# A change to a kernel

A Trainium2 kernel in Tile for eight cores. Each change is traced through the code before it is run; then its result is given, and at the end why.

## The inputs

From the reference program:

~~~python
kernel_name = 'mk_seq_preln_d1_jaxref_r8_476f52'
_drawn_inputs = setup_float32
def setup_float32(seed: int=0):
    np.random.seed(seed)
    _w = jnp.asarray
    def _L0_attn_setup():
        import jax, jax.numpy as jnp
        import numpy as np
        D_MODEL = 256
        GN_EPS = 1e-05
        key = jax.random.key(0)
        ks = jax.random.split(key, 6)
        B, T, D = (4, 256, D_MODEL)
        s = 1.0 / np.sqrt(D)
        return {'x': jax.random.normal(ks[0], (B, T, D), dtype=jnp.float32), 'Wr': jax.random.normal(ks[1], (D, D), dtype=jnp.float32) * s, 'Wk': jax.random.normal(ks[2], (D, D), dtype=jnp.float32) * s, 'Wv': jax.random.normal(ks[3], (D, D), dtype=jnp.float32) * s, 'Wo': jax.random.normal(ks[4], (D, D), dtype=jnp.float32) * s, 'decay': jnp.ones((D,), dtype=jnp.float32) * 0.99, 'gn_weight': jnp.ones((D,), dtype=jnp.float32), 'gn_bias': jnp.zeros((D,), dtype=jnp.float32)}
    _L0_attn_in = _L0_attn_setup()
    def _L0_ffn_setup():
        import jax, jax.numpy as jnp
        import numpy as np
        B, S, D, H = (8, 512, 256, 640)
        def ternarize_weight(w):
            abs_mean = jnp.maximum(jnp.mean(jnp.abs(w)), 1e-05)
            thr = 0.7 * abs_mean
            one = jnp.ones((), dtype=w.dtype)
            q = jnp.where(w > thr, one, jnp.where(w < -thr, -one, jnp.zeros((), dtype=w.dtype)))
            return w + jax.lax.stop_gradient(q * abs_mean - w)
        key = jax.random.key(0)
        k1, k2, k3 = jax.random.split(key, 3)
        x = jax.random.normal(k1, (B, S, D), dtype=jnp.float32)
        w_fc = jax.random.normal(k2, (H, D), dtype=jnp.float32) / np.sqrt(D).astype(np.float32)
        w_proj = jax.random.normal(k3, (D, H), dtype=jnp.float32) / np.sqrt(H).astype(np.float32)
        return {'x': x, 'w_fc': w_fc, 'w_proj': w_proj}
    _L0_ffn_in = _L0_ffn_setup()
    _d = {'L0_attn_x': _L0_attn_in['x'], 'L0_attn_Wr': _L0_attn_in['Wr'], 'L0_attn_Wk': _L0_attn_in['Wk'], 'L0_attn_Wv': _L0_attn_in['Wv'], 'L0_attn_Wo': _L0_attn_in['Wo'], 'L0_attn_decay': _L0_attn_in['decay'], 'L0_attn_gn_weight': _L0_attn_in['gn_weight'], 'L0_attn_gn_bias': _L0_attn_in['gn_bias'], 'L0_ffn_w_fc': _L0_ffn_in['w_fc'], 'L0_ffn_w_proj': _L0_ffn_in['w_proj']}
    _x0 = _d['L0_attn_x']
    _d['L0_attn_x'] = jax.random.normal(jax.random.fold_in(jax.random.key(0), 1), (8, 256, 256), dtype=_x0.dtype)
    del _x0
    return _d
def setup_float32(seed=0):
    import zlib
    import numpy as np
    out = dict(_drawn_inputs(seed))
    spreads = {'L0_attn_decay': (0.9900000095367432, 0.2),
     'L0_attn_gn_weight': (1.0, 0.2),
     'L0_attn_gn_bias': (0.0, 0.1)}
    factors = {}
    for name, (base, spread) in spreads.items():
        noise = np.random.default_rng([zlib.crc32(name.encode()), seed]).standard_normal(out[name].shape)
        drawn = base * np.exp(spread * noise) if base else spread * noise
        out[name] = jnp.asarray(drawn.astype(out[name].dtype))
    for name, factor in factors.items():
        out[name] = (out[name] * factor).astype(out[name].dtype)
    return out
def setup_inputs():
    return {k: jnp.asarray(v).astype(jnp.bfloat16) for k, v in setup_float32(0).items()}
~~~

## The kernel

This version passes the check below. Lines that stand in the diff are not repeated here, as marked.

~~~python
from concourse import mybir
from concourse.libnrt import PhysicalAddress, logical_to_physical_core_id
from concourse.masks import make_identity
from concourse.replica_groups import get_dma_mask_from_physical
BF = mybir.dt.bfloat16
F32 = mybir.dt.float32
U16 = mybir.dt.uint16
ACT = mybir.ActivationFunctionType
ALU = mybir.AluOpType
AX = mybir.AxisListType
LN1E10 = 23.025850929940457
LN1E7 = 16.118095550958317
def input_shard_spec():
    ranks = ("core_a", "core_b", "hbm")
    return {
        "L0_attn_x": (ranks, None, None),
        "L0_ffn_w_fc": (ranks, None),
        "L0_ffn_w_proj": (ranks, None),
    }
def route(arm, src_rank):
    root = arm.logical - arm.logical % 8
    src = logical_to_physical_core_id(root + src_rank, arm.node_id_4, trn_type="TRN2")
    dst = logical_to_physical_core_id(root, arm.node_id_4, trn_type="TRN2")
    pa = PhysicalAddress.from_phys(dst, node_id=arm.node_id_4)
    return pa, get_dma_mask_from_physical(src, dst)
def kernel(tc, ins, outs):
    nc = tc.nc
# ... lines 28 to 49 stand in the diff
        everF = S([128, 2, 8, 80], BF, "everF")
        mineP = S([128, 5, 32], BF, "mineP")
# ... lines 52 to 75 stand in the diff
            posb = S([128, 128], BF, "posb")
# ... lines 77 to 94 stand in the diff
            mv1 = S([128, 2, 2], F32, "mv1")
            lv1 = S([128, 2], F32, "lv1")
            rs1 = S([128, 2], F32, "rs1")
            xn = S([128, 2, 256], BF, "xn")
            du = S([128, 2], F32, "du")
# ... lines 100 to 228 stand in the diff
                    for m in range(2):
# ... lines 230 to 395 stand in the diff
~~~

## The check

Each version is built for the chip and then run in the instruction-level simulator with its race detector on. The run must end, and the outputs must be finite and agree with the reference within bounds. A version can fail by a data race, a semaphore race, a deadlock, NaN or inf, wrong values, a read of memory that it has not written, or a refusal by the build. The simulator fills memory that was never written with NaN and refuses most reads of bytes that still belong to an earlier tile. Tile gives a tile its slot at its first write; tiles of one tag take their slots in the order in which the code first writes them, while other ready work may be reordered; a deadlock over slots is found when the kernel is built.

## Change 1, to the kernel above

~~~diff
--- before.py
+++ after.py
@@ -28,22 +28,14 @@
     pid = nc.partition_id()
     out = outs[0]
     V, A, P, T = nc.vector, nc.scalar, nc.gpsimd, nc.tensor
-    with (
-        tc.sbuf_pool(name="sb", bufs=1) as sb,
-        tc.psum_pool(name="ptr", bufs=3) as ptr,
-        tc.psum_pool(name="pmm", bufs=4) as pmm,
-        tc.psum_pool(name="psm", bufs=1) as psm,
-    ):
+    with tc.sbuf_pool(name="sb", bufs=1) as sb, tc.psum_pool(name="ps", bufs=1) as ps:
         def S(shape, dt, name):
             return sb.tile(shape, dt, name=name)
-        def tp(shape, name, dt=BF):
-            return ptr.tile(shape, dt, name=name, tag="tp")
-        def mm(shape, name):
-            return pmm.tile(shape, F32, name=name, tag="mm")
-        def small(shape, name):
-            return psm.tile(shape, F32, name=name, tag="small")
+        def bank(tag, shape, name, dt=F32):
+            return ps.tile(shape, dt, name=name, tag=tag)
         res = [S([128, 256], BF, f"res{n}") for n in range(2)]
-        every = [S([128, 7, 256], BF, f"every{n}") for n in range(2)]
+        groups = ((1, 4), (4, 8))
+        every = [[S([128, b - a, 256], BF, f"every{n}{a}") for a, b in groups] for n in range(2)]
         mineA = S([128, 2], F32, "mineA")
         everA = S([128, 8, 2], F32, "everA")
         mineF = S([128, 2, 80], BF, "mineF")
@@ -52,24 +44,28 @@
         everP = S([128, 8, 5, 32], BF, "everP")
         with (
             tc.manual_schedule(),
-            tc.collective(replica_groups=[list(range(8))], shared_outs=[everA[:], everF[:], everP[:], every[0][:], every[1][:]], sems=5) as cc,
+            tc.collective(
+                replica_groups=[list(range(8))],
+                shared_outs=[everA[:], everF[:], everP[:]] + [e[:] for n in range(2) for e in every[n]],
+                sems=7,
+            ) as cc,
         ):
             def load(name, src, shape, pat, **kw):
                 t = S(shape, BF, name)
                 nc.sync.dma_start(out=t[:], in_=src.rearrange(pat, **kw) if pat else src)
                 return t
             x = load("x", ins["L0_attn_x"][0], [128, 2, 256], "(n p) d -> p n d", p=128)
+            wr = load("wr", ins["L0_attn_Wr"], [128, 2, 256], "(n p) d -> p n d", p=128)
             wk = load("wk", ins["L0_attn_Wk"], [128, 2, 256], "(n p) d -> p n d", p=128)
             wv = load("wv", ins["L0_attn_Wv"], [128, 2, 256], "(n p) d -> p n d", p=128)
-            dcol = load("dcol", ins["L0_attn_decay"], [128, 2], "(n p) -> p n", p=128)
             fc = load("fc", ins["L0_ffn_w_fc"][:, :], [80, 256], None)
             pj = load("pj", ins["L0_ffn_w_proj"][:, :], [32, 640], None)
-            wr = load("wr", ins["L0_attn_Wr"], [128, 2, 256], "(n p) d -> p n d", p=128)
+            dcol = load("dcol", ins["L0_attn_decay"], [128, 2], "(n p) -> p n", p=128)
             wo = load("wo", ins["L0_attn_Wo"], [128, 2, 256], "(n p) d -> p n d", p=128)
             gwc = load("gwc", ins["L0_attn_gn_weight"], [128, 2], "(n p) -> p n", p=128)
             gbc = load("gbc", ins["L0_attn_gn_bias"], [128, 2], "(n p) -> p n", p=128)
             A.preload_act_table_set("natural_log_exp_and_others")
-            wide = S([128, 512], BF, "wide")
+            wide = S([128, 256], BF, "wide")
             V.memset(wide[:], 0.0)
             negb = S([128, 128], BF, "negb")
             V.memset(negb[:], -1.0 / 65536.0)
@@ -77,18 +73,17 @@
             V.memset(posb[:], 1.0 / 65536.0)
             onesw = S([128, 128], F32, "onesw")
             V.memset(onesw[:], 1.0 / 163840.0)
+            onesg = S([128, 128], F32, "onesg")
+            V.memset(onesg[:], 1.0 / 65536.0)
             onec = S([128, 3], BF, "onec")
             for i, c in enumerate((1.0 / 256.0, 1.0, -1.0 / 256.0)):
                 V.memset(onec[:, i : i + 1], c)
-            stat = S([128, 2], BF, "stat")
             ident = S([128, 128], BF, "ident")
             make_identity(nc, ident[:])
-            nident = S([80, 80], BF, "nident")
-            V.tensor_scalar(out=nident[:], in0=ident[0:80, 0:80], scalar1=-1.0, scalar2=None, op0=ALU.mult)
             iota = S([128, 256], F32, "iota")
             P.iota(iota[:], pattern=[[-1, 256]], base=0, channel_multiplier=0, allow_small_or_imprecise_dtypes=True)
-            pwarm = mm([128, 512], "pwarm")
-            def warm(k, n=128):
+            def warm(k, tag, n=128):
+                pwarm = bank(tag, [128, 256], "pwarm")
                 for _ in range(k):
                     T.matmul(pwarm[:, 0:n], lhsT=ident[:], rhs=wide[:, 0:n], start=True, stop=True)
             st1 = S([128, 2, 6], F32, "st1")
@@ -100,129 +95,144 @@
             de = S([128, 2], F32, "de")
             dlg = S([128, 2], F32, "dlg")
             dd = S([128, 2], F32, "dd")
-            gg = S([128, 2, 256], F32, "gg")
+            gg = [S([128, 256], F32, f"gg{m}") for m in range(2)]
             nm1 = S([128, 2], F32, "nm1")
-            for n in range(2):
-                V.bn_stats(out=st1[:, n, :], in_=x[:, n, :])
-            for n in range(2):
-                V.bn_aggr(out=mv1[:, n, :], in_=st1[:, n, :])
-            def lnv(n):
-                A.activation(out=lv1[:, n : n + 1], in_=mv1[:, n, 1:2], func=ACT.Ln, bias=1e-5)
-            def expv(n):
-                A.activation(out=rs1[:, n : n + 1], in_=lv1[:, n : n + 1], func=ACT.Exp, scale=-0.5)
-            def norm(n):
-                V.tensor_scalar(out=xn[:, n, :], in0=x[:, n, :], scalar1=mv1[:, n, 0:1], scalar2=rs1[:, n : n + 1], op0=ALU.subtract, op1=ALU.mult)
+            xnT = S([128, 2, 2, 128], BF, "xnT")
+            wkT = S([128, 2, 2, 128], BF, "wkT")
+            wvT = S([128, 2, 2, 128], BF, "wvT")
+            wrT = S([128, 2, 2, 128], BF, "wrT")
+            def flat(t):
+                return t[:].rearrange("p a b c -> p (a b) c")
             def transposes(p, blocks):
                 for j, b in enumerate(blocks):
                     T.transpose(p[:, j, :], b, ident[:])
             def wblocks(w):
                 return [w[:, m, dk * 128 : dk * 128 + 128] for m in range(2) for dk in range(2)]
-            def flat(t):
-                return t[:].rearrange("p a b c -> p (a b) c")
-            xnT = S([128, 2, 2, 128], BF, "xnT")
-            wkT = S([128, 2, 2, 128], BF, "wkT")
-            wvT = S([128, 2, 2, 128], BF, "wvT")
-            wrT = S([128, 2, 2, 128], BF, "wrT")
-            warm(11)
-            pwk = tp([128, 4, 128], "pwk")
+            def norm(n):
+                V.tensor_scalar(out=xn[:, n, :], in0=x[:, n, :], scalar1=mv1[:, n, 0:1], scalar2=rs1[:, n : n + 1], op0=ALU.subtract, op1=ALU.mult)
+            for n in range(2):
+                V.bn_stats(out=st1[:, n, :], in_=x[:, n, :])
+            for n in range(2):
+                V.bn_aggr(out=mv1[:, n, :], in_=st1[:, n, :])
+            warm(11, "B3")
+            pwr = bank("B2", [128, 4, 128], "pwr", BF)
+            transposes(pwr, wblocks(wr))
+            V.tensor_copy(out=flat(wrT), in_=pwr[:])
+            pwk = bank("B3", [128, 4, 128], "pwk", BF)
             transposes(pwk, wblocks(wk))
-            pwv = tp([128, 4, 128], "pwv")
+            pwv = bank("B4", [128, 4, 128], "pwv", BF)
             transposes(pwv, wblocks(wv))
-            warm(4)
-            lnv(0)
-            lnv(1)
-            expv(0)
-            expv(1)
-            A.activation(out=du[:], in_=dcol[:], func=ACT.Relu, bias=LN1E7)
-            A.copy(out=flat(wkT), in_=pwk[:])
-            A.activation(out=de[:], in_=du[:], func=ACT.Exp, scale=-1.0, bias=LN1E7)
-            A.copy(out=flat(wvT), in_=pwv[:])
-            A.activation(out=dlg[:], in_=de[:], func=ACT.Ln, bias=1.0)
+            for n in range(2):
+                A.activation(out=lv1[:, n : n + 1], in_=mv1[:, n, 1:2], func=ACT.Ln, bias=1e-5)
+            for n in range(2):
+                A.activation(out=rs1[:, n : n + 1], in_=lv1[:, n : n + 1], func=ACT.Exp, scale=-0.5)
+            P.tensor_scalar(out=nm1[:], in0=mv1[:, :, 0], scalar1=-1.0, scalar2=1.0, op0=ALU.mult, op1=ALU.mult)
             norm(0)
             norm(1)
-            pxn0 = tp([128, 2, 128], "pxn0")
-            transposes(pxn0, [xn[:, 0, dk * 128 : dk * 128 + 128] for dk in range(2)])
-            pxn1 = tp([128, 2, 128], "pxn1")
-            transposes(pxn1, [xn[:, 1, dk * 128 : dk * 128 + 128] for dk in range(2)])
-            fab = S([80, 256], BF, "fab")
-            pab = S([32, 640], BF, "pab")
-            V.tensor_scalar(out=fab[:].bitcast(U16), in0=fc[:].bitcast(U16), scalar1=0x7FFF, scalar2=None, op0=ALU.bitwise_and)
-            V.tensor_scalar(out=pab[:].bitcast(U16), in0=pj[:].bitcast(U16), scalar1=0x7FFF, scalar2=None, op0=ALU.bitwise_and)
-            V.tensor_copy(out=xnT[:, 0], in_=pxn0[:])
-            V.tensor_copy(out=xnT[:, 1], in_=pxn1[:])
-            xc = S([128, 2, 256], BF, "xc")
-            P.tensor_scalar(out=nm1[:], in0=mv1[:, :, 0], scalar1=-1.0, scalar2=1.0, op0=ALU.mult, op1=ALU.mult)
-            for n in range(2):
-                P.tensor_scalar(out=xc[:, n, :], in0=x[:, n, :], scalar1=1.0, scalar2=nm1[:, n : n + 1], op0=ALU.mult, op1=ALU.add)
-            def project(wT, m, name):
-                p = mm([128, 256], name)
+            A.activation(out=du[:], in_=dcol[:], func=ACT.Relu, bias=LN1E7)
+            A.activation(out=de[:], in_=du[:], func=ACT.Exp, scale=-1.0, bias=LN1E7)
+            A.copy(out=flat(wkT), in_=pwk[:])
+            A.activation(out=dlg[:], in_=de[:], func=ACT.Ln, bias=1.0)
+            pw = bank("B0", [128, 320], "pw", BF)
+            for dk in range(2):
+                T.transpose(pw[:, dk * 80 : dk * 80 + 80], fc[:, dk * 128 : dk * 128 + 128], ident[0:80, 0:80])
+            for h in range(5):
+                T.transpose(pw[:, 160 + h * 32 : 160 + h * 32 + 32], pj[:, h * 128 : h * 128 + 128], ident[0:32, 0:32])
+            V.tensor_copy(out=flat(wvT), in_=pwv[:])
+            pxn = [bank("B5", [128, 2, 128], "pxn0", BF), bank("B6", [128, 2, 128], "pxn1", BF)]
+            for n in range(2):
+                transposes(pxn[n], [xn[:, n, dk * 128 : dk * 128 + 128] for dk in range(2)])
+            V.tensor_copy(out=xnT[:, 0], in_=pxn[0][:])
+            V.tensor_copy(out=xnT[:, 1], in_=pxn[1][:])
+            V.tensor_reduce(out=mineA[:], in_=pw[:].rearrange("p (i c) -> p i c", i=2), axis=AX.X, op=ALU.add, apply_absolute_value=True)
+            cc.remote_dma_broadcast_einops(everA[:], mineA[:], remote_sem=cc.sems[0], repeat="R p f -> S p R f")
+            cc.wait_inc(cc.sems[0], 16, acquire=[everA[:]])
+            for m in range(2):
+                A.activation(out=gg[m][:], in_=iota[:], func=ACT.Exp, scale=dlg[:, m : m + 1], bias=LN1E10)
+            A.activation(out=dd[:], in_=dlg[:], func=ACT.Exp, scale=-1.0)
+            def project(wT, m, tag, name):
+                p = bank(tag, [128, 256], name)
                 for dk in range(2):
                     T.matmul(p[:], lhsT=wT[:, m, dk, :], rhs=xnT[:, :, dk, :], start=(dk == 0), stop=(dk == 1))
                 return p
-            psA = small([128, 2], "psA")
-            for j in range(2):
-                T.matmul(psA[:, 0:1], lhsT=fab[:, j * 128 : j * 128 + 128], rhs=onec[0:80, 1:2], start=(j == 0), stop=(j == 1))
-            for j in range(5):
-                T.matmul(psA[:, 1:2], lhsT=pab[:, j * 128 : j * 128 + 128], rhs=onec[0:32, 1:2], start=(j == 0), stop=(j == 4))
-            A.copy(out=mineA[:], in_=psA[:])
-            A.activation(out=gg[:, 0, :], in_=iota[:], func=ACT.Exp, scale=dlg[:, 0:1], bias=LN1E10)
-            A.activation(out=gg[:, 1, :], in_=iota[:], func=ACT.Exp, scale=dlg[:, 1:2], bias=LN1E10)
-            A.activation(out=dd[:], in_=dlg[:], func=ACT.Exp, scale=-1.0)
-            cc.remote_dma_broadcast_einops(everA[:], mineA[:], remote_sem=cc.sems[0], repeat="R p f -> S p R f")
-            cc.wait_inc(cc.sems[0], 16, acquire=[everA[:]])
-            pwr = tp([128, 4, 128], "pwr")
-            transposes(pwr, wblocks(wr))
-            V.tensor_copy(out=flat(wrT), in_=pwr[:])
-            pk0 = project(wkT, 0, "pk0")
-            pwo = tp([128, 4, 128], "pwo")
-            transposes(pwo, [wo[:, q, m * 128 : m * 128 + 128] for m in range(2) for q in range(2)])
-            pk1 = project(wkT, 1, "pk1")
-            pws = small([128, 2], "pws")
-            for m in range(2):
-                for q in range(2):
-                    T.matmul(pws[:, m : m + 1], lhsT=wo[:, q, m * 128 : m * 128 + 128], rhs=onec[:, 2:3], start=(q == 0), stop=(q == 1))
-            pr0 = project(wrT, 0, "pr0")
-            pv0 = project(wvT, 0, "pv0")
-            pr1 = project(wrT, 1, "pr1")
-            pv1 = project(wvT, 1, "pv1")
-            ptot = small([128, 16], "ptot")
-            T.matmul(ptot[:], lhsT=onesw[:], rhs=everA[:].rearrange("p r i -> p (r i)"), start=True, stop=True)
             woT = S([128, 2, 256], BF, "woT")
-            nwb = S([128, 2], F32, "nwb")
-            nwbb = S([128, 2], BF, "nwbb")
+            woG = S([128, 2, 256], BF, "woG")
             gwf = S([128, 2], F32, "gwf")
             P.tensor_copy(out=gwf[:], in_=gwc[:])
-            nwg = S([128, 2], F32, "nwg")
-            woG = S([128, 2, 256], BF, "woG")
+            xc = S([128, 2, 256], BF, "xc")
+            for n in range(2):
+                P.tensor_scalar(out=xc[:, n, :], in0=x[:, n, :], scalar1=1.0, scalar2=nm1[:, n : n + 1], op0=ALU.mult, op1=ALU.add)
+            pk0 = project(wkT, 0, "B2", "pk0")
+            pr0 = project(wrT, 0, "B5", "pr0")
+            pwo = bank("B7", [128, 4, 128], "pwo", BF)
+            transposes(pwo, [wo[:, q, m * 128 : m * 128 + 128] for m in range(2) for q in range(2)])
+            pk1 = project(wkT, 1, "B3", "pk1")
+            pws = bank("B1", [128, 2], "pws")
+            for m in range(2):
+                for q in range(2):
+                    T.matmul(pws[:, m : m + 1], lhsT=wo[:, q, m * 128 : m * 128 + 128], rhs=onec[:, 2:3], start=(q == 0), stop=(q == 1))
+            pr1 = project(wrT, 1, "B6", "pr1")
+            pv0 = project(wvT, 0, "B4", "pv0")
+            pv1 = project(wvT, 1, "B7", "pv1")
+            ptot = bank("B1", [128, 2], "ptot")
+            for r_ in range(8):
+                T.matmul(ptot[:], lhsT=onesw[:], rhs=everA[:, r_, :], start=(r_ == 0), stop=(r_ == 7))
             kg = [S([128, 256], F32, f"kg{m}") for m in range(2)]
             kvg = [S([128, 256], F32, f"kvg{m}") for m in range(2)]
             ss = [S([128, 256], BF, f"ss{m}") for m in range(2)]
             r = [S([128, 256], BF, f"r{m}") for m in range(2)]
-            o = S([128, 2, 256], BF, "o")
+            o = [S([128, 256], BF, f"o{m}") for m in range(2)]
             def vkg(m, pk):
-                V.scalar_tensor_tensor(out=kg[m][:], in0=gg[:, m, :], scalar=1.0, in1=pk[:], op0=ALU.min, op1=ALU.mult)
+                V.scalar_tensor_tensor(out=kg[m][:], in0=gg[m][:], scalar=1.0, in1=pk[:], op0=ALU.min, op1=ALU.mult)
             def vkvg(m, pv):
                 V.tensor_tensor(out=kvg[m][:], in0=kg[m][:], in1=pv[:], op=ALU.mult)
             def vscan(m):
                 V.tensor_tensor_scan(out=ss[m][:], data0=dd[:, m : m + 1].broadcast_to([128, 256]), data1=kvg[m][:], initial=0.0, op0=ALU.mult, op1=ALU.add)
             def vout(m):
-                V.tensor_tensor(out=o[:, m, :], in0=ss[m][:], in1=r[m][:], op=ALU.mult)
+                V.tensor_tensor(out=o[m][:], in0=ss[m][:], in1=r[m][:], op=ALU.mult)
+            nwb = S([128, 2], F32, "nwb")
             prs = (pr0, pr1)
+            A.activation(out=pr0[:], in_=pr0[:], func=ACT.Relu, bias=40.0)
             A.copy(out=nwb[:], in_=pws[:])
-            A.copy(out=nwbb[:], in_=nwb[:])
-            A.activation(out=pr0[:], in_=pr0[:], func=ACT.Relu, bias=40.0)
             A.copy(out=woT[:].rearrange("p a (b c) -> p (a b) c", b=2), in_=pwo[:])
             A.activation(out=pr1[:], in_=pr1[:], func=ACT.Relu, bias=40.0)
             for p in prs:
                 A.activation(out=p[:], in_=p[:], func=ACT.Exp, scale=-1.0, bias=40.0)
             for p in prs:
                 A.activation(out=p[:], in_=p[:], func=ACT.Ln, bias=1.0)
+            for m in range(2):
+                A.activation(out=r[m][:], in_=prs[m][:], func=ACT.Exp, scale=-1.0)
+            nwbb = S([128, 2], BF, "nwbb")
+            P.tensor_copy(out=nwbb[:], in_=nwb[:])
+            nwg = S([128, 2], F32, "nwg")
             P.tensor_tensor(out=nwg[:], in0=nwb[:], in1=gwf[:], op=ALU.mult)
             for m in range(2):
                 P.tensor_scalar(out=woG[:, m, :], in0=woT[:, m, :], scalar1=gwf[:, m : m + 1], scalar2=nwg[:, m : m + 1], op0=ALU.mult, op1=ALU.add)
             nwgb = S([128, 2], BF, "nwgb")
             P.tensor_copy(out=nwgb[:], in_=nwg[:])
-            pxc = tp([128, 2, 2, 128], "pxc", F32)
+            thr = S([128, 2], F32, "thr")
+            nthr = S([128, 2], F32, "nthr")
+            am1 = S([128, 2], F32, "am1")
+            fpos = S([128, 160], BF, "fpos")
+            ppos = S([128, 160], BF, "ppos")
+            wfT = pw[:, 0:160]
+            wpT = pw[:, 160:320]
+            vkg(0, pk0)
+            vkg(1, pk1)
+            vkvg(0, pv0)
+            vscan(0)
+            vkvg(1, pv1)
+            vscan(1)
+            V.tensor_scalar(out=thr[:], in0=ptot[:], scalar1=1e-5, scalar2=0.7, op0=ALU.max, op1=ALU.mult)
+            vout(0)
+            V.tensor_scalar(out=nthr[:], in0=ptot[:], scalar1=1e-5, scalar2=-0.7, op0=ALU.max, op1=ALU.mult)
+            vout(1)
+            V.tensor_scalar(out=am1[:], in0=ptot[:], scalar1=1e-5, scalar2=None, op0=ALU.max)
+            V.tensor_scalar(out=fpos[:], in0=wfT, scalar1=thr[:, 0:1], scalar2=None, op0=ALU.is_gt)
+            V.scalar_tensor_tensor(out=mineF[:].rearrange("p a b -> p (a b)"), in0=wfT, scalar=nthr[:, 0:1], in1=fpos[:], op0=ALU.is_lt, op1=ALU.subtract)
+            cc.remote_dma_broadcast_einops(everF[:], mineF[:], remote_sem=cc.sems[1], repeat="R p a b -> S p a R b")
+            cc.wait_inc(cc.sems[1], 16, acquire=[everF[:]])
+            pxc = bank("B4", [128, 2, 2, 128], "pxc")
             for n in range(2):
                 for q in range(2):
                     T.matmul(pxc[:, n, q, :], lhsT=xc[:, n, q * 128 : q * 128 + 128], rhs=ident[:], start=True, stop=False)
@@ -230,166 +240,149 @@
                         gb = gbc[:, m : m + 1].broadcast_to([128, 128])
                         T.matmul(pxc[:, n, q, :], lhsT=woT[:, m, q * 128 : q * 128 + 128], rhs=gb, start=False, stop=False)
                         T.matmul(pxc[:, n, q, :], lhsT=nwbb[:, m : m + 1].broadcast_to([128, 128]), rhs=gb, start=False, stop=(m == 1))
-            pB = mm([128, 256], "pB")
+            pB = bank("B2", [128, 256], "pB")
             for m in range(2):
                 T.matmul(pB[:], lhsT=negb[:], rhs=woG[:, m, :], start=(m == 0), stop=(m == 1))
             nB = S([128, 256], BF, "nB")
-            for m in range(2):
-                A.activation(out=r[m][:], in_=prs[m][:], func=ACT.Exp, scale=-1.0)
-            xcT = S([128, 2, 2, 128], BF, "xcT")
-            vkg(0, pk0)
-            vkg(1, pk1)
-            vkvg(0, pv0)
-            vscan(0)
-            vkvg(1, pv1)
-            am = S([128, 2], F32, "am")
-            thr = S([128, 2], F32, "thr")
-            V.tensor_reduce(out=am[:], in_=ptot[:].rearrange("p (r i) -> p i r", r=8), axis=AX.X, op=ALU.add)
-            vscan(1)
-            V.tensor_scalar(out=thr[:], in0=am[:], scalar1=1e-5, scalar2=0.7, op0=ALU.max, op1=ALU.mult)
-            fpos = S([80, 256], BF, "fpos")
-            fneg = S([80, 256], BF, "fneg")
-            ppos = S([32, 640], BF, "ppos")
-            pneg = S([32, 640], BF, "pneg")
-            V.tensor_scalar(out=fpos[:], in0=fc[:], scalar1=thr[0:80, 0:1], scalar2=None, op0=ALU.is_gt)
-            V.tensor_scalar(out=fneg[:], in0=fc[:], scalar1=-1.0, scalar2=thr[0:80, 0:1], op0=ALU.mult, op1=ALU.is_gt)
-            warm(6)
-            pqf = tp([128, 2, 80], "pqf", F32)
-            for dk in range(2):
-                T.matmul(pqf[:, dk, :], lhsT=fpos[:, dk * 128 : dk * 128 + 128], rhs=ident[0:80, 0:80], start=True, stop=False)
-                T.matmul(pqf[:, dk, :], lhsT=fneg[:, dk * 128 : dk * 128 + 128], rhs=nident[:], start=False, stop=True)
             A.copy(out=nB[:], in_=pB[:])
-            A.copy(out=mineF[:], in_=pqf[:])
-            cc.remote_dma_broadcast_einops(everF[:], mineF[:], remote_sem=cc.sems[1], repeat="R p a b -> S p a R b")
-            cc.wait_inc(cc.sems[1], 16, acquire=[everF[:]])
-            warm(8)
-            vout(0)
-            vout(1)
-            V.tensor_scalar(out=ppos[:], in0=pj[:], scalar1=thr[0:32, 1:2], scalar2=None, op0=ALU.is_gt)
-            sq = [S([128, 256], BF, f"sq{m}") for m in range(2)]
-            with nc.allow_low_precision(reason="128 rounded parts of one sum"):
-                for m in range(2):
-                    A.activation(out=sq[m][:], in_=o[:, m, :], func=ACT.Square, accum_out=stat[:, m : m + 1])
-            A.copy(out=xcT[:, 0], in_=pxc[:, 0])
-            psum = small([128, 1], "psum")
+            xcT = [S([128, 2, 128], BF, f"xcT{n}") for n in range(2)]
+            for n in range(2):
+                A.copy(out=xcT[n][:], in_=pxc[:, n])
+            pT = bank("B3", [128, 2, 2, 128], "pT")
+            def outproj(m):
+                for n in range(2):
+                    for q in range(2):
+                        T.matmul(pT[:, n, q, :], lhsT=woG[:, m, q * 128 : q * 128 + 128], rhs=o[m][:, n * 128 : n * 128 + 128], start=(m == 0 and n == 0 and q == 0), stop=False)
+            psum = bank("B1", [128, 1], "psum")
+            pG = bank("B5", [128, 128], "pG")
+            def gram(m):
+                for n in range(2):
+                    b = o[m][:, n * 128 : n * 128 + 128]
+                    T.matmul(pG[:], lhsT=b, rhs=b, start=(m == 0 and n == 0), stop=(m == 1 and n == 1))
+            outproj(0)
+            gram(0)
+            gram(1)
             for j in range(4):
-                T.matmul(psum[:], lhsT=o[:, j // 2, (j % 2) * 128 : (j % 2) * 128 + 128], rhs=onec[:, 1:2], start=(j == 0), stop=(j == 3))
+                T.matmul(psum[:], lhsT=o[j // 2][:, (j % 2) * 128 : (j % 2) * 128 + 128], rhs=onec[:, 1:2], start=(j == 0), stop=(j == 3))
+            outproj(1)
             sumb = S([128, 1], BF, "sumb")
             V.tensor_copy(out=sumb[:], in_=psum[:])
-            V.tensor_scalar(out=pneg[:], in0=pj[:], scalar1=-1.0, scalar2=thr[0:32, 1:2], op0=ALU.mult, op1=ALU.is_gt)
-            pT = [mm([128, 2, 128], f"pT{n}") for n in range(2)]
-            for m in range(2):
-                for n in range(2):
-                    for q in range(2):
-                        T.matmul(pT[n][:, q, :], lhsT=woG[:, m, q * 128 : q * 128 + 128], rhs=o[:, m, n * 128 : n * 128 + 128], start=(m == 0 and q == 0), stop=False)
-            pst = small([128, 3], "pst")
-            T.matmul(pst[:, 0:1], lhsT=posb[:], rhs=sumb[:], start=True, stop=True)
-            T.matmul(pst[:, 1:2], lhsT=negb[:], rhs=sumb[:], start=True, stop=True)
-            for n in range(2):
-                for q in range(2):
-                    T.matmul(pT[n][:, q, :], lhsT=nB[:, q * 128 : q * 128 + 128], rhs=sumb[:].broadcast_to([128, 128]), start=False, stop=(q == 1))
-            for m in range(2):
-                T.matmul(pst[:, 2:3], lhsT=posb[:], rhs=stat[:, m : m + 1], start=(m == 0), stop=(m == 1))
-            pqp = tp([128, 5, 32], "pqp", F32)
-            for h in range(5):
-                T.matmul(pqp[:, h, :], lhsT=ppos[:, h * 128 : h * 128 + 128], rhs=ident[0:32, 0:32], start=True, stop=False)
-                T.matmul(pqp[:, h, :], lhsT=pneg[:, h * 128 : h * 128 + 128], rhs=nident[0:32, 0:32], start=False, stop=True)
+            sqd = S([128, 128], BF, "sqd")
+            stat = S([128, 1], F32, "stat")
+            V.scalar_tensor_tensor(out=sqd[:], in0=pG[:], scalar=1.0, in1=ident[:], op0=ALU.mult, op1=ALU.mult, accum_out=stat[:])
+            V.tensor_scalar(out=ppos[:], in0=wpT, scalar1=thr[:, 1:2], scalar2=None, op0=ALU.is_gt)
+            pmu = bank("B1", [128, 2], "pmu")
+            T.matmul(pmu[:, 0:1], lhsT=posb[:], rhs=sumb[:], start=True, stop=True)
+            T.matmul(pmu[:, 1:2], lhsT=negb[:], rhs=sumb[:], start=True, stop=True)
+            for n in range(2):
+                for q in range(2):
+                    T.matmul(pT[:, n, q, :], lhsT=nB[:, q * 128 : q * 128 + 128], rhs=sumb[:].broadcast_to([128, 128]), start=False, stop=(n == 1 and q == 1))
+            pE = bank("B1", [128, 1], "pE")
+            T.matmul(pE[:], lhsT=onesg[:], rhs=stat[:], start=True, stop=True)
             msq = S([128, 1], F32, "msq")
-            V.tensor_scalar(out=msq[:], in0=pst[:, 0:1], scalar1=pst[:, 1:2], scalar2=1e-5, op0=ALU.mult, op1=ALU.add)
+            V.tensor_scalar(out=msq[:], in0=pmu[:, 0:1], scalar1=pmu[:, 1:2], scalar2=1e-5, op0=ALU.mult, op1=ALU.add)
             nmu = S([128, 1], BF, "nmu")
-            V.tensor_copy(out=nmu[:], in_=pst[:, 1:2])
-            ev = S([128, 1], F32, "ev")
-            V.tensor_scalar(out=ev[:], in0=pst[:, 2:3], scalar1=msq[:], scalar2=1e-5, op0=ALU.add, op1=ALU.mult)
-            V.tensor_copy(out=xcT[:, 1], in_=pxc[:, 1])
+            V.tensor_copy(out=nmu[:], in_=pmu[:, 1:2])
+            V.scalar_tensor_tensor(out=mineP[:].rearrange("p a b -> p (a b)"), in0=wpT, scalar=nthr[:, 1:2], in1=ppos[:], op0=ALU.is_lt, op1=ALU.subtract)
+            cc.remote_dma_broadcast_einops(everP[:], mineP[:], remote_sem=cc.sems[2], repeat="R p a b -> S p R a b")
+            cc.wait_inc(cc.sems[2], 16, acquire=[everP[:]])
             lgv = S([128, 1], F32, "lgv")
             std = S([128, 1], F32, "std")
             rstd = S([128, 1], F32, "rstd")
-            A.activation(out=lgv[:], in_=pst[:, 2:3], func=ACT.Ln, bias=msq[:])
+            A.activation(out=lgv[:], in_=pE[:], func=ACT.Ln, bias=msq[:])
             A.activation(out=std[:], in_=lgv[:], func=ACT.Exp, scale=0.5)
             A.activation(out=rstd[:], in_=lgv[:], func=ACT.Exp, scale=-0.5)
-            A.copy(out=mineP[:], in_=pqp[:])
-            cc.remote_dma_broadcast_einops(everP[:], mineP[:], remote_sem=cc.sems[2], repeat="R p a b -> S p R a b")
-            cc.wait_inc(cc.sems[2], 16, acquire=[everP[:]])
-            pM = small([128, 3], "pM")
+            ev = S([128, 1], F32, "ev")
+            V.tensor_scalar(out=ev[:], in0=pE[:], scalar1=msq[:], scalar2=1e-5, op0=ALU.add, op1=ALU.mult)
+            sc = S([128, 1], F32, "sc")
+            V.tensor_scalar(out=sc[:], in0=am1[:, 0:1], scalar1=am1[:, 0:1], scalar2=am1[:, 1:2], op0=ALU.mult, op1=ALU.mult)
+            pM = bank("B1", [128, 3], "pM")
             for n in range(2):
                 for m in range(2):
-                    T.matmul(pM[:, n : n + 1], lhsT=o[:, m, n * 128 : n * 128 + 128], rhs=nwgb[:, m : m + 1], start=(m == 0), stop=False)
+                    T.matmul(pM[:, n : n + 1], lhsT=o[m][:, n * 128 : n * 128 + 128], rhs=nwgb[:, m : m + 1], start=(m == 0), stop=False)
                     T.matmul(pM[:, n : n + 1], lhsT=nmu[:].broadcast_to([128, 128]), rhs=nwgb[:, m : m + 1], start=False, stop=(m == 1))
             for m in range(2):
                 T.matmul(pM[:, 2:3], lhsT=nwbb[:, m : m + 1].broadcast_to([128, 128]), rhs=gbc[:, m : m + 1], start=(m == 0), stop=(m == 1))
-            warm(8)
-            chunks = ((0, 3), (3, 2))
-            ph = {}
-            fcT = everF[:].rearrange("p a r b -> p a (r b)")
-            y = S([128, 2, 2, 128], BF, "y")
-            ysq = S([128, 2, 2, 128], BF, "ysq")
-            for n in range(2):
-                V.scalar_tensor_tensor(out=y[:, n], in0=xcT[:, n], scalar=std[:], in1=pT[n][:], op0=ALU.mult, op1=ALU.add)
-            for n in range(2):
-                V.tensor_tensor(out=ysq[:, n], in0=y[:, n], in1=y[:, n], op=ALU.mult)
             xm = S([128, 2], F32, "xm")
             V.tensor_scalar(out=xm[:], in0=mv1[:, :, 0], scalar1=pM[:, 2:3], scalar2=None, op0=ALU.subtract)
+            warm(8, "B7")
+            fcT = everF[:].rearrange("p a r b -> p a (r b)")
+            y = [S([128, 2, 128], BF, f"y{n}") for n in range(2)]
+            ysq = [S([128, 2, 128], BF, f"ysq{n}") for n in range(2)]
+            for n in range(2):
+                V.scalar_tensor_tensor(out=y[n][:], in0=xcT[n][:], scalar=std[:], in1=pT[:, n], op0=ALU.mult, op1=ALU.add)
+            for n in range(2):
+                V.tensor_tensor(out=ysq[n][:], in0=y[n][:], in1=y[n][:], op=ALU.mult)
             nrstd = S([128, 1], F32, "nrstd")
             V.tensor_scalar(out=nrstd[:], in0=rstd[:], scalar1=-1.0, scalar2=None, op0=ALU.mult)
             xm1 = S([128, 2], F32, "xm1")
             V.scalar_tensor_tensor(out=xm1[:], in0=pM[:, 0:2], scalar=nrstd[:], in1=xm[:], op0=ALU.mult, op1=ALU.add)
-            am1 = S([128, 2], F32, "am1")
-            V.tensor_scalar(out=am1[:], in0=am[:], scalar1=1e-5, scalar2=None, op0=ALU.max)
-            sc = S([128, 1], F32, "sc")
-            V.tensor_scalar(out=sc[:], in0=am1[:, 0:1], scalar1=am1[:, 0:1], scalar2=am1[:, 1:2], op0=ALU.mult, op1=ALU.mult)
-            rl = [S([128, 5, 128], BF, f"rl{n}") for n in range(2)]
-            hid = [S([128, 5, 128], BF, f"hid{n}") for n in range(2)]
-            def ffn1(n):
-                for h0, nh in chunks:
-                    ph[n, h0] = mm([128, nh, 128], f"ph{n}{h0}")
+            chunks = ((0, 3), (3, 2))
+            tags = (("B2", "B6"), ("B7", "B5"))
+            hid = [[S([128, nh, 128], BF, f"hid{n}{h0}") for h0, nh in chunks] for n in range(2)]
+            rl = [[S([128, nh, 128], BF, f"rl{n}{h0}") for h0, nh in chunks] for n in range(2)]
+            ph = [[], []]
+            for n in range(2):
+                for i, (h0, nh) in enumerate(chunks):
+                    p = bank(tags[n][i], [128, nh, 128], f"ph{n}{h0}")
+                    ph[n].append(p)
                     for h in range(nh):
                         for dk in range(2):
-                            T.matmul(ph[n, h0][:, h, :], lhsT=fcT[:, dk, (h0 + h) * 128 : (h0 + h) * 128 + 128], rhs=y[:, n, dk, :], start=(dk == 0), stop=(dk == 1))
-            def relusq(n):
-                for h0, nh in chunks:
-                    A.activation(out=rl[n][:, h0 : h0 + nh, :], in_=ph[n, h0][:], func=ACT.Relu)
-                    V.tensor_tensor(out=hid[n][:, h0 : h0 + nh, :], in0=rl[n][:, h0 : h0 + nh, :], in1=rl[n][:, h0 : h0 + nh, :], op=ALU.mult)
-            for n in range(2):
-                ffn1(n)
-            relusq(0)
-            for h0, nh in chunks:
-                A.activation(out=rl[1][:, h0 : h0 + nh, :], in_=ph[1, h0][:], func=ACT.Relu)
-            py = []
-            for n in range(2):
-                py.append(tp([128, 2, 128], f"py{n}", F32))
-                for q in range(2):
-                    T.matmul(py[n][:, q, :], lhsT=y[:, n, q, :], rhs=ident[:], start=True, stop=True)
-            pV = small([128, 2], "pV")
-            for n in range(2):
-                for q in range(2):
-                    T.matmul(pV[:, n : n + 1], lhsT=ysq[:, n, q, :], rhs=onec[:, 0:1], start=(q == 0), stop=(q == 1))
+                            T.matmul(p[:, h, :], lhsT=fcT[:, dk, (h0 + h) * 128 : (h0 + h) * 128 + 128], rhs=y[n][:, dk, :], start=(dk == 0), stop=(dk == 1))
+            def relu(n, i):
+                A.activation(out=rl[n][i][:], in_=ph[n][i][:], func=ACT.Relu, scale=-1.0)
+            def square(n, i):
+                V.tensor_tensor(out=hid[n][i][:], in0=rl[n][i][:], in1=rl[n][i][:], op=ALU.mult)
+            def vrelu(n, i):
+                V.tensor_scalar(out=rl[n][i][:], in0=ph[n][i][:], scalar1=0.0, scalar2=None, op0=ALU.min)
+            py = [bank("B0", [128, 2, 128], "py0"), bank("B4", [128, 2, 128], "py1")]
+            for n in range(2):
+                for q in range(2):
+                    T.matmul(py[n][:, q, :], lhsT=y[n][:, q, :], rhs=ident[:], start=True, stop=True)
+            pV = bank("B1", [128, 2], "pV")
+            for n in range(2):
+                for q in range(2):
+                    T.matmul(pV[:, n : n + 1], lhsT=ysq[n][:, q, :], rhs=onec[:, 0:1], start=(q == 0), stop=(q == 1))
+            x1 = [S([128, 256], F32, f"x1{n}") for n in range(2)]
+            def back(n):
+                A.activation(out=x1[n][:], in_=py[n][:].rearrange("p a b -> p (a b)"), func=ACT.Identity, scale=rstd[:], bias=xm1[:, n : n + 1])
             ve2 = S([128, 2], F32, "ve2")
+            iv2 = S([128, 2], F32, "iv2")
+            f2 = S([128, 2], F32, "f2")
+            relu(0, 0)
+            relu(0, 1)
+            relu(1, 0)
+            back(0)
+            back(1)
+            square(0, 0)
+            square(0, 1)
+            vrelu(1, 1)
             V.tensor_scalar(out=ve2[:], in0=pV[:], scalar1=ev[:], scalar2=None, op0=ALU.add)
-            iv2 = S([128, 2], F32, "iv2")
+            square(1, 1)
             V.reciprocal(out=iv2[:], in_=ve2[:])
-            x1 = S([128, 2, 256], F32, "x1")
-            for n in range(2):
-                A.activation(out=x1[:, n, :], in_=py[n][:].rearrange("p a b -> p (a b)"), func=ACT.Identity, scale=rstd[:], bias=xm1[:, n : n + 1])
-            f2 = S([128, 2], F32, "f2")
-            V.tensor_scalar(out=f2[:], in0=iv2[:], scalar1=sc[:], scalar2=None, op0=ALU.mult)
-            for h0, nh in chunks:
-                V.tensor_tensor(out=hid[1][:, h0 : h0 + nh, :], in0=rl[1][:, h0 : h0 + nh, :], in1=rl[1][:, h0 : h0 + nh, :], op=ALU.mult)
-            for n in range(2):
-                pf = mm([128, 256], f"pf{n}")
-                for h in range(5):
-                    T.matmul(pf[:], lhsT=hid[n][:, h, :], rhs=everP[:, :, h, :], start=(h == 0), stop=(h == 4))
-                V.scalar_tensor_tensor(out=res[n][:], in0=pf[:], scalar=f2[:, n : n + 1], in1=x1[:, n, :], op0=ALU.mult, op1=ALU.add)
+            square(1, 0)
+            V.tensor_scalar(out=f2[:], in0=iv2[:], scalar1=sc[:], scalar2=-1.0, op0=ALU.mult, op1=ALU.mult)
+            for n in range(2):
+                pf = bank(("B3", "B2")[n], [128, 256], f"pf{n}")
+                order = [(i, h) for i in ((0, 1), (1, 0))[n] for h in range(chunks[i][1])]
+                for j, (i, h) in enumerate(order):
+                    T.matmul(pf[:], lhsT=hid[n][i][:, h, :], rhs=everP[:, :, chunks[i][0] + h, :], start=(j == 0), stop=(j == 4))
+                V.scalar_tensor_tensor(out=res[n][:], in0=pf[:], scalar=f2[:, n : n + 1], in1=x1[n][:], op0=ALU.mult, op1=ALU.add)
             for arm in tc.SwitchCoreId([mybir.EngineType.Pool]):
                 rank = arm.logical % 8
                 pa, mask = route(arm, rank)
                 if rank:
+                    g = int(rank >= 4)
                     for n in range(2):
-                        cc.remote_dma(every[n][:, rank - 1, :], res[n][:], remote_sem=cc.sems[3 + n], pid=pa.pnc, routing_id=pa.rid, dma_engine_mask=mask)
+                        cc.remote_dma(every[n][g][:, rank - groups[g][0], :], res[n][:], remote_sem=cc.sems[3 + 2 * n + g], pid=pa.pnc, routing_id=pa.rid, dma_engine_mask=mask)
                 else:
-                    cc.wait_entry_barrier(synchronizes=[every[0][:], every[1][:]])
-                    inc = sum(route(arm, r)[1].bit_count() for r in range(1, 8))
+                    cc.wait_entry_barrier(synchronizes=[e[:] for n in range(2) for e in every[n]])
                     for n in range(2):
-                        cc.wait_inc(cc.sems[3 + n], inc, acquire=[every[n][:]])
+                        for g, (a, b) in enumerate(groups):
+                            inc = sum(route(arm, k)[1].bit_count() for k in range(a, b))
+                            cc.wait_inc(cc.sems[3 + 2 * n + g], inc, acquire=[every[n][g][:]])
         for n in range(2):
             nc.sync.dma_start(out=out[0, n * 128 : n * 128 + 128, :], in_=res[n][:], cond=(pid == 0))
-            nc.sync.dma_start(out=out[1:8, n * 128 : n * 128 + 128, :].rearrange("b p d -> p b d"), in_=every[n][:], cond=(pid == 0))
+        for n in range(2):
+            for g, (a, b) in enumerate(groups):
+                nc.sync.dma_start(out=out[a:b, n * 128 : n * 128 + 128, :].rearrange("b p d -> p b d"), in_=every[n][g][:], cond=(pid == 0))
~~~

### Trace

1. The diff in order.
 - Pools: `ptr`/`pmm`/`psm` (3+4+1) become one pool `ps`, bufs=1, with tags B0 to B7. `every` splits by rank group.
 - Collective: `shared_outs` gains two tiles, `sems` goes 5 to 7.
 - Setup: `wr` loads earlier, `wide` shrinks to 256, `onesg` is added, `nident` and the bf16 `stat` go.
 - Front: `pw` holds transposed `fc`/`pj`; `mineA` comes from `tensor_reduce`; `fab`/`pab`/`psA` go.
 - Middle: `ptot` becomes [128,2]; ternary signs come from `pw`; `gram` replaces the Square accumulation; `pT` merges into one bank.
 - Tail: negated FFN weights, `vrelu`, `f2` times -1, four return semaphores.

2. PSUM space. Eight tags at bufs=1 make eight slots. `pT` and `pxc` are [128,2,2,128] fp32 = 2048 bytes, exactly a bank; `ph*` with nh=3 is 1536, `pw` 640, `pwk` 1024. The Trainium skill's PSUM page gives 8 banks of 2 KiB per partition. All banks are used and nothing spills.

3. Could one-slot tags make a cycle? Each tag is walked against each engine's code order.
 - B0: `pw`, `py0`. The last `pw` reader is `mineP` on V, which needs `nthr` and `ppos`; `py0` comes later on T.
 - B2: `pwr`, `pk0`, `pB`, `ph00`, `pf1`. Releasers: V `wrT` copy, `vkg(0)`, A `nB` copy, `relu(0,0)`. Of T's work, each needs only what is earlier.
 - B3: `pwarm`, `pwk`, `pk1`, `pT`, `pf0`. Releasers: T itself, A `wkT`, `vkg(1)`, the two `y` instructions.
 - B4: `pwv`, `pv0`, `pxc`, `py1`. Releasers: V `wvT`, `vkvg(0)`, A `xcT`.
 - B5: `pxn0`, `pr0`, `pG`, `ph13`. `pG` waits for A's `r[0]`, printed before A's `nB`; `ph13` waits for `sqd`.
 - B6: `pxn1`, `pr1`, `ph03`.
 - B7: `pwo`, `pv1`, warm, `ph10`. `pv1` waits for A's `woT` copy, which stands after `relu pr0` and the `nwb` copy; their producers `pr0`, `pwo`, `pws` all precede `pv1` on T. A's `relu pr1` needs `pr1`, also earlier on T.

4. B1 is the longest chain: `pws`, `ptot`, `psum`, `pmu`, `pE`, `pM`, `pV`. `ptot` waits for A `nwb`. `psum` waits for V `am1`, earlier on V than `sumb`. `pmu` waits for `sumb`. `pE` waits for `msq`, `nmu`, and needs `stat` from the earlier `sqd`. `pM` waits for A `lgv` and V `ev`; `lgv` needs `msq`. `pV` waits for V `xm1`, which follows `y` and `ysq` on V, neither of which needs `pV`; `ve2` comes after. No back edge exists.

5. Pool order: send A, wait sems[0], `gwf`, `xc`, `nwbb`, `nwg`, `woG`, `nwgb`, send F, wait, send P, wait. `mineP` reaches back through `pmu`, `psum`, `o`, `pw`; none needs `everF`. Every core sends before each wait, so the cores do not wait on each other in a circle. `pxc` needs `xc`, which now follows the first wait, a delay only.

6. Accumulation bits. In `pT` only (m=0,n=0,q=0) starts; the skill says this clears the whole bank's bits. Then (0,1), (1,0), (1,1) find clear bits and overwrite; m=1 adds, and `nB` adds last. Nothing else writes B3 between, and the columns are disjoint. `pG` starts once, stops at (1,1). `ptot` runs r_=0 start to r_=7 stop. `pM`, `pV`, `pws`, `pmu`, `pxc` finish each group before the next start. No partial sum is lost.

7. Transposes into `pw`: dk at bytes 0 and 160, h at 320+64h, counts 80 and 32. All are even and word-aligned, so the skill's paired-word rule places every element. The ends are 160 and 320 elements, and the reduce reads only those 320. All bytes are written before the read.

8. Statistics. `mineA[:, i]` sums 160 absolutes per partition; `onesw` = 1/163840 over 128 partitions and 8 ranks: 128·160·8 = 163840. The mean is right.

9. Signs. `(w < nthr) - (w > thr)` gives -q. `mineF` viewed (a b) matches columns dk·80+row; `mineP` matches h·32+row. Does the minus survive? `ph` = -h; `relu` uses scale -1, giving relu(h); `vrelu` gives min(-h,0), whose square is equal. `everP` is also negated, so `pf` = -result, and `f2` has scalar2=-1.0. The signs cancel.

10. Gram trace: diagonal i of `pG` sums o² over partitions and four blocks; multiplying by `ident` keeps it, `stat` collects it per partition, and `onesg` = 1/65536 over 128 partitions gives the mean of 256·256 values. `pE` with `msq` = -mu²+1e-5 gives the variance plus eps. This assumes `accum_out` of `scalar_tensor_tensor` adds along the row. A product would give zero; the code names no reduction, and the Trainium skill does not say for this form. The DVE description of a per-partition accumulator for a fused reduce fits a sum. A residual risk remains. `stat` is fp32, so the dropped low-precision guard is not needed.

11. Operand legality. `sqd` has one PSUM tensor and one SBUF tensor. `mineF`/`mineP` read `pw` in PSUM beside SBUF `fpos`/`ppos`. In `msq` the second PSUM operand is a pointer scalar, which the skill exempts. Pool reads `nwb`, `mv1`, `x`, `woT`, all SBUF. `pB` and `pxc` reach SBUF through A.

12. Bank conflicts. `pw` is read only on V after T's transposes. `pE` is read by A and V; they are same-bank accesses of one tile, which the tile dependencies serialise. Each `ph` bank has one reader, `ph13` V and the rest A. Closed.

13. Return path. Ranks 1 to 3 give g=0, slots 0 to 2 of a 3-wide tile; 4 to 7 give g=1, slots 0 to 3 of 4. Semaphores 3+2n+g give 3,4,5,6, within 7. Each wait sums the mask bits over exactly its senders `range(a, b)`. The entry barrier names all four tiles; outputs `out[1:4]` and `out[4:8]` match the tile widths. No increment of one group can satisfy another's wait.

14. Tail indices. `order` for n=1 is chunk 1 (h 3,4), then chunk 0 (h 0,1,2): five matmuls, stop at j=4. `hid[1][1]` comes from `vrelu`, `hid[1][0]` from A `relu(1,0)`; all four squares are issued before `pf`. Removed names `nident`, `fab`, `am`, `pst`, `small` have no remaining printed use.

15. Forecast: no fault followed through. The riskiest new access is the shared-bank `pT` with a single start, closed by the bank-wide clear and disjoint columns; the remaining doubt is the unnamed reduction of `accum_out`. A pass is expected.

Verdict before the run: it passes the check (chance of passing: 83 in 100).

### Result

The version passed the check.

## Why change 1 passed

A near version deadlocked:

~~~text
concourse.bass_interp.DeadlockException: Deadlock detected!
Tile psum_371 (needed by I-381, InstMatmult from kernel.py::265) is waiting for a slot of tag 'B1' of pool 'ps' (bufs=1); all of that tag's slots are held by ptot_283.
If the tiles on a line above must be live at the same time, raise bufs= for their tag or give some of them another tag.
Core 0, ins I-382, InstMatmult from kernel.py::265 deadlocked waiting for instruction I-381, InstMatmult from kernel.py::265 to start in instruction I-382
Core 0, ins I-383, InstMatmult from kernel.py::265 deadlocked waiting for instruction I-382, InstMatmult from kernel.py::265 to start in instruction I-383
[cut]
~~~

From that version to this one:

~~~diff
--- before.py
+++ after.py
@@ -228,4 +228,5 @@
             V.tensor_scalar(out=nthr[:], in0=ptot[:], scalar1=1e-5, scalar2=-0.7, op0=ALU.max, op1=ALU.mult)
             vout(1)
+            V.tensor_scalar(out=am1[:], in0=ptot[:], scalar1=1e-5, scalar2=None, op0=ALU.max)
             V.tensor_scalar(out=fpos[:], in0=wfT, scalar1=thr[:, 0:1], scalar2=None, op0=ALU.is_gt)
             V.scalar_tensor_tensor(out=mineF[:].rearrange("p a b -> p (a b)"), in0=wfT, scalar=nthr[:, 0:1], in1=fpos[:], op0=ALU.is_lt, op1=ALU.subtract)
@@ -294,5 +295,4 @@
             ev = S([128, 1], F32, "ev")
             V.tensor_scalar(out=ev[:], in0=pE[:], scalar1=msq[:], scalar2=1e-5, op0=ALU.add, op1=ALU.mult)
-            V.tensor_scalar(out=am1[:], in0=ptot[:], scalar1=1e-5, scalar2=None, op0=ALU.max)
             sc = S([128, 1], F32, "sc")
             V.tensor_scalar(out=sc[:], in0=am1[:, 0:1], scalar1=am1[:, 0:1], scalar2=am1[:, 1:2], op0=ALU.mult, op1=ALU.mult)
~~~

The easiest place to break is tag `B1`. The pool `ps` has `bufs=1`, and `B1` carries `pws`, `ptot`, `psum`, `pmu`, `pE`, `pM` and `pV` in turn. A tile gets the slot only when the previous tile's last reader is done. The message shows such a wait: the tag's only slot is "held by ptot_283" while `psum_371` waits.

`ptot` has three readers: `thr`, `nthr` and `am1`. In this version all three stand on the vector engine before `fpos`; they read only `ptot`, and none of the vector work ahead of them needs `psum` or a later `B1` tile. `psum` then gets its slot, and `V.tensor_copy(out=sumb[:], in_=psum[:])` follows.

In the near version the `am1` line stood after `ev`, which reads `pE`. `psum` could not start until `am1` had read `ptot`. On the vector engine, `am1` stood behind `sumb`, which reads `psum`, and behind `ev`, whose `pE` comes later in the same slot chain. The message names `psum_371` and `ptot_283`, not `am1`; but `am1` is the only reader of `ptot` that stood behind `sumb`, and its line is the only one that moved between the version that deadlocked and the one that passed.

The other seven tags also have a last reader before anything that depends on the successor. The `pT` bank has one `start`, and the PSUM page's bank-wide clear lets the other columns overwrite first.

The trace in hindsight. The forecast was right. Step 4 decided it: "`psum` waits for V `am1`, earlier on V than `sumb`" is exactly the order whose reversal deadlocked, although step 15 named `pT` as the riskiest access instead of `B1`.

Step 5 is false in "`xc`, which now follows the first wait, a delay only": `cc.wait_inc` there executes nothing and holds no engine; later accesses to `everA` wait.

Step 10 rested on a guess that `accum_out` adds along the row. The pass settles that for the simulator; on a chip it is not run.

To carry over. When several PSUM tiles are moved onto one tag with `bufs=1` under `tc.manual_schedule()`, list every access to each tile, reads and writes, and check that its last one stands, in its engine's order, before anything that depends on the next tile of that tag.
